# A change to a kernel

A Trainium2 kernel in raw Bass. Each change is traced through the code before it is run; then its result is given, and at the end why.

## The inputs

The reference program's inputs, by name, type and shape:

~~~text
x: float32 [32, 64, 256]
ctx_2048: float32 [32, 64, 256]
L0_xattn_Wh: float32 [2, 128, 128]
L0_xattn_wg_w: float32 [256, 256]
L0_xattn_wo_w: float32 [256, 256]
L0_xattn_gn_gamma: float32 [256]
L0_xattn_gn_beta: float32 [256]
L0_ffn_gate_w: float32 [16, 256]
L0_ffn_w_gate: float32 [16, 176, 256]
L0_ffn_w_up: float32 [16, 176, 256]
L0_ffn_w_down: float32 [16, 256, 176]
L1_ffn_gate_w: float32 [16, 256]
L1_ffn_expert_up_w: float32 [16, 352, 256]
L1_ffn_expert_down_w: float32 [16, 256, 176]
L1_ffn_shared_up_w: float32 [704, 256]
L1_ffn_shared_down_w: float32 [256, 352]
~~~

## The kernel

This version passes the check below. Parts that the changes do not touch are left out, as marked.

~~~python
from contextlib import ExitStack
import numpy as np
import concourse.bass as bass
from concourse import mybir
F32 = mybir.dt.float32
F32R = mybir.dt.float32r
BF16 = mybir.dt.bfloat16
ALU = mybir.AluOpType
ACT = mybir.ActivationFunctionType
AX = mybir.AxisListType.X
P = 128
B, S, D = 32, 64, 256
TOK = B * S
NT = TOK // P
DK = D // P
BLK = 512
NBLK = TOK // BLK
TPB = BLK // P
E = 16
HID = 176
SHARED = 352
EXPERT_SLABS = E * HID // P
NM = (EXPERT_SLABS, -(-(E * HID + SHARED) // P))
ROWS = 16
HALF = P // ROWS
HALF_SLABS = HID // ROWS
TOPK = (6, 4)
GROUPS, TOPG = 4, 2
HEADS, HD = 16, 16
RH = 2
PAIRS = HEADS // 2
HPH = HEADS // DK
SPREAD_ACT = 4
VW = 2 * (HD + 1)
WCOLS = 3 * DK * P
LN_EPS, GN_EPS = 1e-5, 1e-3
MASKED = -10000.0
RAW, UNROLL = 4, 4
PREP_STEPS = 13
STATS_FROM = 9
PREP_FROM = (7, 6)
PIECES = 2
def retention_mixture_layers(nc, x_d, ctxT_d, ctxV_d, wh_d, wg_d, wo_d, gamma_d, beta_d, router_d,
# ... lines 44 to 46 left out
    with ExitStack() as ctx:
        def sb(name, shape, dt=F32):
            return ctx.enter_context(nc.sbuf_tensor(name, shape, dt))
        def sem(name):
            return ctx.enter_context(nc.semaphore(name))
        x = sb("x", [P, NT, D])
        ident = sb("ident", [P, P])
        identb = sb("identb", [P, P], BF16)
        mean_var = sb("mean_var", [P, 4, NT, 2])
# ... lines 56 to 59 left out
        xn = sb("xn", [P, 2, 2, D])
        x_hi = sb("x_hi", [P, 2, DK, BLK], F32R)
        x_lo = sb("x_lo", [P, 2, DK, BLK], F32R)
        big = sb("big", [P, 4 * TOK])
        xT = big[:, 0:DK * TOK].rearrange("p (k n) -> p k n", k=DK)
# ... lines 65 to 67 left out
        ctxV = sb("ctxV", [P, B, PAIRS, HD])
        val_buf = sb("val_buf", [P, B * PAIRS * VW])
        kT = val_buf[:, 0:DK * TOK].rearrange("p (k n) -> p k n", k=DK)
        vals = val_buf[:, :].rearrange("p (b i w) -> p b i w", b=B, i=PAIRS)
        work = sb("work", [P, 8 * BLK])
        def pair_of(at, width):
            return work[:, at:at + 2 * width].rearrange("p (s n) -> p s n", s=2)
        vt, gate, gate_g, gate_b, yn, wy, wyT = (pair_of(2 * D * n, D) for n in range(7))
        sg, sgc, h = (pair_of(2 * BLK * n, BLK) for n in range(3))
        ysb = pair_of(6 * BLK, BLK)
        probs, probsT = (pair_of(4 * BLK * n, 2 * BLK) for n in range(2))
        free_at = [DK * TOK]
        def until_values(width):
            free_at[0] += width
            return val_buf[:, free_at[0] - width:free_at[0]]
        wh = until_values(RH * P).rearrange("p (h n) -> p h n", h=RH)
        wg = until_values(DK * D).rearrange("p (k n) -> p k n", k=DK)
        wo = until_values(DK * D).rearrange("p (k n) -> p k n", k=DK)
        gamma = until_values(D)
# ... lines 87 to 96 left out
        head_mask = sb("head_mask", [P, HPH])
        cbig = sb("cbig", [P, BLK], BF16)
        floor = sb("floor", [P, S])
        smax = sb("smax", [P, 2, HEADS])
# ... lines 101 to 112 left out
        top = sb("top", [P, TPB, 8])
        gcand = sb("gcand", [P, TPB, GROUPS + 8 - TOPG])
        gleft = sb("gleft", [P, TPB, GROUPS + 8 - TOPG])
        gmask = sb("gmask", [P, TPB, GROUPS])
        cw = sb("cw", [P, TPB, E])
        cwp = sb("cwp", [P, TPB, P], BF16)
        cwT = sb("cwT", [P, BLK], BF16)
        weights = sb("weights", [P, 2, E // HALF, BLK])
        one = sb("one", [P, BLK])
        w_raw = sb("w_raw", [P, RAW, WCOLS])
        sel = sb("sel", [P, E // HALF, P], BF16)
        w_hi = sb("w_hi", [P, 2, WCOLS], F32R)
        w_lo = sb("w_lo", [P, 2, WCOLS], F32R)
        h_hi = sb("h_hi", [P, 2, BLK], F32R)
        h_lo = sb("h_lo", [P, 2, BLK], F32R)
        psum = ctx.enter_context(nc.psum_tensor("psum", [P, 8, 512], F32))
        bank = [psum[:, i, :] for i in range(8)]
        prep_bank = bank[5]
        def xn_of(ln, t):
            return xn[:, t // 2 % 2 if ln == 0 else ln % 2, t % 2]
        def tr_bank(ln, t):
            if ln == 0:
                return bank[t % 4][:, 0:D]
            if ln == 2:
                return bank[0][:, 0:D]
            return bank[0][:, D:2 * D] if (ln, t // TPB) == (3, 0) else prep_bank[:, 0:D]
        def sum_bank(b):
            return psum[:, 6:8, :] if b + 1 < NBLK else psum[:, 2:4, :]
        def logits_at(ln, j):
            at = bank[1] if (ln, j) == (3, 0) else prep_bank
            return at[:, PAIRS * VW:PAIRS * VW + TPB * 2 * E].rearrange("p (t k e) -> p t k e", t=TPB, k=2)
        def cwT_at(ln, j):
            if (ln, j) == (3, 0):
                return bank[0].bitcast(BF16)[:, BLK:2 * BLK]
            return prep_bank.bitcast(BF16)[:, 0:BLK]
        x_in = [sem(f"x_in{j}") for j in range(NBLK)]
        ctx_in = [sem(f"ctx_in{j}") for j in range(NBLK)]
        ident_in, consts_in, wh_in, attw_in, vals_in = (
            sem(n) for n in ("ident_in", "consts_in", "wh_in", "attw_in", "vals_in"))
        var_ready, rstd_ready, xn_ready, tr_done, tr_evac = (
            [sem(f"{n}{ln}") for ln in range(4)]
            for n in ("var_ready", "rstd_ready", "xn_ready", "tr_done", "tr_evac"))
        memset_done, tr_hi = sem("memset_done"), sem("tr_hi")
        q_done, k_done, q_evac, k_evac, ret_scores, ret_attn, ret_dup, ret_diag = (
            sem(n) for n in ("q_done", "k_done", "q_evac", "k_evac", "ret_scores", "ret_attn", "ret_dup", "ret_diag"))
        v_done, v_evac, g_done, g_relu, gates_ready, o_done, gn_var, gn_ready, wy_ready, wyT_done, wyT_evac, \
            proj_done, x_added = (sem(n) for n in (
                "v_done", "v_evac", "g_done", "g_relu", "gates_ready", "o_done", "gn_var", "gn_ready", "wy_ready",
                "wyT_done", "wyT_evac", "proj_done", "x_added"))
        router_split, logits_done, z_ready, ez_ready, cwp_ready, cwT_done, cwT_evac, weights_done, weights_ready = (
            sem(n) for n in ("router_split", "logits_done", "z_ready", "ez_ready", "cwp_ready", "cwT_done", "cwT_evac",
                             "weights_done", "weights_ready"))
        w_in = [sem(f"w_in{j}") for j in range(RAW)]
        up_hi, down_hi, up_split, down_split, gate_done, up_done, down_done = (
            sem(n) for n in ("up_hi", "down_hi", "up_split", "down_split", "gate_done", "up_done", "down_done"))
        silu_ready, sgc_ready, h_ready, h_hi_ready, h_lo_ready, y_evac, yT_done, y_added = (
            sem(n) for n in ("silu_ready", "sgc_ready", "h_ready", "h_hi_ready", "h_lo_ready", "y_evac",
                             "yT_done", "y_added"))
        keys_act, keys_pool, vals_clear, vals_ready, s_done, s_evac, smax_ready, shifted, probs_ready, pT_done, \
            pT_evac, pv_done, att_added = (sem(n) for n in (
                "keys_act", "keys_pool", "vals_clear", "vals_ready", "s_done", "s_evac", "smax_ready", "shifted",
                "probs_ready", "pT_done", "pT_evac", "pv_done", "att_added"))
        dve_chain, pool_chain, out_done = sem("dve_chain"), sem("pool_chain"), sem("out_done")
        STEPS = NBLK * sum(NM)
        def blocks(layer):
            return [(b, layer * NBLK * NM[0] + b * NM[layer]) for b in range(NBLK)]
        def over_steps(eng, layer, first, step):
            turns = (EXPERT_SLABS - PREP_STEPS - 1) // UNROLL
            peel = EXPERT_SLABS - 1 - turns * UNROLL
            for m in range(peel):
                step(first + m, m, first + m)
            with eng.Fori(0, turns) as turn:
                for u in range(UNROLL):
                    m = turn * UNROLL + (peel + u)
                    step(m + first, m, first + peel + u)
            for m in range(EXPERT_SLABS - 1, NM[layer]):
                step(first + m, m, first + m)
        def piece_of(k):
            n = B // (PIECES * NBLK)
            return slice(n * k, n * (k + 1))
        def keys_of(t, head):
            return keys[:, t % 2, :, :, head], ctxT[:, :, P * t:P * (t + 1)].rearrange("p g (b s) -> p g b s", b=2)
        def preparation(layer, b, m):
            return (2 * layer + 1, b + 1) if isinstance(m, int) and m < PREP_STEPS and b + 1 < NBLK else None
        def at_least(eng, semaphore, value):
            if not isinstance(value, int) or value > 0:
                eng.wait_ge(semaphore, value)
        block = ctx.enter_context(nc.Block())
        @block.sync
        def _(sp):
            sp.dma_start(ident[:], identf_d).then_inc(ident_in, 16)
            for j in range(NBLK):
                sp.dma_start(x[:, TPB * j:TPB * (j + 1), :],
                             x_d[BLK * j:BLK * (j + 1), :].rearrange("(t p) d -> p t d", p=P)).then_inc(x_in[j], 16)
                if j == 0:
                    sp.dma_start(wh, wh_d).then_inc(wh_in, 16)
                cols = slice(BLK * j, BLK * (j + 1))
                sp.dma_start(ctxT[:, :, cols], ctxT_d[:, :, cols]).then_inc(ctx_in[j], 16)
            for dst, src in ((wg, wg_d), (wo, wo_d), (gamma, gamma_d), (beta, beta_d),
                             (dmask, dmask_d), (dup, dup_d)):
                sp.dma_start(dst, src).then_inc(attw_in, 16)
            for dst, src in ((identb[:], identb_d), (sel[:], sel_d), (router[:], router_d),
                             (head_mask[:], head_mask_d), (cbig[:], cbig_d), (floor[:], floor_d)):
                sp.dma_start(dst, src).then_inc(consts_in, 16)
            sp.dma_start(ctxV[:].rearrange("p b i d -> p (b i d)"), ctxV_d).then_inc(vals_in, 16)
            def store(b):
                sp.wait_ge(y_added, NBLK + b + 1)
                sp.dma_start(out_d[BLK * b:BLK * (b + 1), :].rearrange("(t p) d -> p t d", p=P),
                             x[:, TPB * b:TPB * (b + 1), :]).then_inc(out_done, 16)
            def load(n, m, s):
                at_least(sp, down_split, n - (RAW - 1))
                sp.dma_start(w_raw[:, s % RAW, :], w_of[m]).then_inc(w_in[s % RAW], 16)
            for layer in range(2):
                w_of = w_d[layer]
                for b, first in blocks(layer):
                    over_steps(sp, layer, first, load)
                    if layer == 1 and b > 0:
                        store(b - 1)
            store(NBLK - 1)
            sp.wait_ge(out_done, 16 * NBLK)
        @block.gpsimd
        def _(pool):
            count = [0]
            def chain(ins):
                count[0] += 1
                ins.then_inc(pool_chain, 1)
                pool.wait_ge(pool_chain, count[0])
            def norm_scale(ln, j):
                t = slice(TPB * j, TPB * (j + 1))
                pool.wait_ge(var_ready[ln], j + 1)
                chain(pool.tensor_scalar(var_eps[:, ln, t], mean_var[:, ln, t, 1], LN_EPS, None, ALU.add))
                pool.tensor_tensor(rstd[:, ln, t], var_eps[:, ln, t], minus_half[:, t], ALU.pow).then_inc(rstd_ready[ln], 1)
            chain(pool.memset(minus_half[:], -0.5))
            pool.memset(attn_diag, 0.0).then_inc(memset_done, 1)
            for k in range(8 - TOPK[1]):
                pool.memset(cand[:, :, E + k:E + k + 1], 2.0 + k).then_inc(memset_done, 1)
            for k in range(8 - TOPG):
                pool.memset(gcand[:, :, GROUPS + k:GROUPS + k + 1], 2.0 + k).then_inc(memset_done, 1)
            pool.memset(cwp[:], 0.0).then_inc(memset_done, 1)
            pool.memset(one[:], 1.0).then_inc(memset_done, 1)
            for j in range(NBLK):
                norm_scale(0, j)
            pool.wait_ge(attw_in, 16 * 6)
            for t in range(NT):
                p = t % 2
                if t in (PREP_FROM[0], PREP_FROM[0] + TPB):
                    norm_scale(1, (t - PREP_FROM[0]) // TPB)
                pool.wait_ge(g_relu, t + 1)
                at_least(pool, wy_ready, t - 1)
                pool.tensor_tensor(gate_g[:, p], gate[:, p], gamma, ALU.mult)
                pool.tensor_tensor(gate_b[:, p], gate[:, p], beta, ALU.mult).then_inc(gates_ready, 1)
                pool.wait_ge(gn_var, t + 1)
                chain(pool.tensor_scalar(gn_ve[:, p:p + 1], gn_mv[:, p, 1:2], GN_EPS, None, ALU.add))
                pool.tensor_tensor(gn_rstd[:, p:p + 1], gn_ve[:, p:p + 1], minus_half[:, 0:1],
                                   ALU.pow).then_inc(gn_ready, 1)
            def split_up(n, s):
                q, r, up = s % 2, s % RAW, slice(0, 2 * DK * P)
                pool.wait_ge(up_hi, n + 1)
                pool.tensor_tensor(w_lo[:, q, up], w_raw[:, r, up], w_hi[:, q, up], ALU.subtract) \
                    .then_inc(up_split, 1)
            def split_down(n, s):
                q, r, down = s % 2, s % RAW, slice(2 * DK * P, WCOLS)
                pool.wait_ge(down_hi, n + 1)
                pool.tensor_tensor(w_lo[:, q, down], w_raw[:, r, down], w_hi[:, q, down], ALU.subtract) \
                    .then_inc(down_split, 1)
            def values_piece(b, k):
                a, piece = k % 2, PIECES * b + k // 2
                rows, at, seqs = slice(S * a, S * (a + 1)), a * (HD + 1), piece_of(piece)
                pool.wait_ge(vals_clear, piece + 1)
                pool.wait_ge(vals_in, 16)
                pool.tensor_copy(vals[rows, seqs, :, at:at + HD], ctxV[rows, seqs]).then_inc(vals_ready, 1)
                pool.wait_ge(vals_ready, 2 * PIECES * b + k + 1)
            split_up(0, 0)
            for layer in range(2):
                for b, first in blocks(layer):
                    def step(n, m, s):
                        if not (isinstance(n, int) and n == STEPS - 1):
                            split_up(n + 1, s + 1)
                        split_down(n, s)
                        if isinstance(m, int) and m == EXPERT_SLABS - 1 and b + 2 < NBLK:
                            norm_scale(2 * layer + 1, b + 2)
                        if layer == 0 and isinstance(m, int) and 9 <= m < 9 + 2 * PIECES:
                            pool.wait_ge(down_split, n + 1)
                            values_piece(b, m - 9)
                    over_steps(pool, layer, first, step)
                if layer == 0:
                    def spread(t):
                        at_least(pool, s_done, t - 1)
                        for head in range(SPREAD_ACT, HPH):
                            dst, src = keys_of(t, head)
                            mask = head_mask[:, head:head + 1].unsqueeze(2).unsqueeze(3).broadcast_to([P, DK, 2, S])
                            last = pool.tensor_tensor(dst, src, mask, ALU.mult)
                        last.then_inc(keys_pool, 1)
# ... lines 306 to 319 left out
        def _(act):
            def high(ln, t):
                act.wait_ge(tr_done[ln], t + 1)
                cols = slice(P * (t % TPB), P * (t % TPB + 1))
                act.copy(x_hi[:, t // TPB % 2, :, cols],
                         tr_bank(ln, t).rearrange("p (k n) -> p k n", k=DK)).then_inc(tr_hi, 1)
            def router_exp(ln, j):
                act.wait_ge(z_ready, NBLK * (ln // 2) + j + 1)
                act.activation(ez[:], z[:], ACT.Exp).then_inc(ez_ready, 1)
            def combine_weights(ln, j):
                act.wait_ge(cwT_done, NBLK * (ln // 2) + j + 1)
                at_least(act, weights_done, NBLK * (ln // 2) + j)
                act.copy(cwT[:], cwT_at(ln, j)).then_inc(cwT_evac, 1)
            def spread_weights(ln, j):
                act.wait_ge(weights_done, NBLK * (ln // 2) + j + 1)
                act.copy(weights[:, j % 2], psum[:, 4:6, :]).then_inc(weights_ready, 1)
            def prepare(ln, j, m):
                if 1 <= m < 1 + TPB:
                    high(ln, TPB * j + m - 1)
                if m == 5:
                    router_exp(ln, j)
                if m == 11:
                    combine_weights(ln, j)
                if m == 12:
                    spread_weights(ln, j)
            def prepare_rest(ln, begin):
                for m in range(begin, PREP_STEPS):
                    prepare(ln, 0, m)
            def up_high(n, s):
                q, r, up = s % 2, s % RAW, slice(0, 2 * DK * P)
                act.wait_ge(w_in[r], (n - r) * (16 // RAW) + 16)
                at_least(act, up_done, n - 1)
                act.copy(w_hi[:, q, up], w_raw[:, r, up]).then_inc(up_hi, 1)
            for t in range(NT):
                act.wait_ge(tr_done[0], t + 1)
                act.copy(xT[:, :, P * t:P * (t + 1)],
                         tr_bank(0, t).rearrange("p (k n) -> p k n", k=DK)).then_inc(tr_evac[0], 1)
                if t % TPB == TPB - 1:
                    for n in range(RH * (t // TPB), RH * (t // TPB + 1)):
                        act.wait_ge(k_done, n + 1)
                        act.copy(kT[:, n % RH, BLK * (n // RH):BLK * (n // RH + 1)], bank[4 + n % 2]).then_inc(k_evac, 1)
            for i in range(NT + 3):
                if i < NT:
                    act.wait_ge(v_done, i + 1)
                    at_least(act, o_done, i - 1)
                    act.copy(vt[:, i % 2], bank[3][:, 0:D]).then_inc(v_evac, 1)
                    act.wait_ge(g_done, i + 1)
                    at_least(act, gates_ready, i - 1)
                    act.activation(gate[:, i % 2], bank[2][:, 0:D], ACT.Relu).then_inc(g_relu, 1)
                if i >= 3:
                    j = i - 3
                    act.wait_ge(wyT_done, j + 1)
                    at_least(act, proj_done, j - 1)
                    act.copy(wyT[:, j % 2], bank[4][:, 0:D]).then_inc(wyT_evac, 1)
                if PREP_FROM[0] < i:
                    prepare(1, 0, i - PREP_FROM[0] - 1)
                if i == NT // 2:
                    up_high(0, 0)
            def spread(t):
                at_least(act, s_done, t - 1)
                for head in range(SPREAD_ACT):
                    dst, src = keys_of(t, head)
                    last = act.activation(dst, src, ACT.Copy, scale=head_mask[:, head:head + 1])
                last.then_inc(keys_act, 1)
            def mixture(layer):
                def sum_to_sbuf(b, through):
                    act.wait_ge(down_done, through)
                    at_least(act, yT_done, NBLK * layer + b)
                    act.copy(ysb, psum[:, 6:8, :]).then_inc(y_evac, 1)
                for b, first in blocks(layer):
                    def step(n, m, s):
                        q, r, down = s % 2, s % RAW, slice(2 * DK * P, WCOLS)
                        if isinstance(m, int) and m == 1 and b > 0:
                            sum_to_sbuf(b - 1, first)
                        if not (isinstance(n, int) and n == STEPS - 1):
                            up_high(n + 1, s + 1)
                        act.wait_ge(gate_done, n + 1)
                        at_least(act, sgc_ready, n - 1)
                        act.activation(sg[:, q], bank[q], ACT.Silu).then_inc(silu_ready, 1)
                        at_least(act, down_done, n - 1)
                        act.copy(w_hi[:, q, down], w_raw[:, r, down]).then_inc(down_hi, 1)
                        if preparation(layer, b, m) and m != 5:
                            prepare(*preparation(layer, b, m), m)
                        act.wait_ge(h_ready, n + 1)
                        act.copy(h_hi[:, q], h[:, q]).then_inc(h_hi_ready, 1)
                        if preparation(layer, b, m) and m == 5:
                            prepare(*preparation(layer, b, m), m)
                    over_steps(act, layer, first, step)
                if layer == 0:
                    spread(0)
                sum_to_sbuf(NBLK - 1, first + NM[layer])
            prepare_rest(1, PREP_STEPS - 2)
            mixture(0)
            def queries(t):
                act.wait_ge(tr_done[2], t + 1)
                at_least(act, s_done, t - 1)
                act.copy(q_t[:, t % 2], tr_bank(2, t).rearrange("p (k n) -> p k n", k=DK)).then_inc(tr_evac[2], 1)
            queries(0)
            for i in range(NT + 2):
                if i >= 2:
                    j = i - 2
                    act.wait_ge(pT_done, j + 1)
                    at_least(act, pv_done, j - 1)
                    act.copy(probsT[:, j % 2], psum[:, 2:4, :].rearrange("p k n -> p (k n)")).then_inc(pT_evac, 1)
                if i + 1 < NT:
                    spread(i + 1)
# ... lines 426 to 434 left out
        def _(dve):
            count = [0]
            def chain(ins):
                count[0] += 1
                ins.then_inc(dve_chain, 1)
                dve.wait_ge(dve_chain, count[0])
            def norm_stats(ln, j):
                for t in range(TPB * j, TPB * (j + 1)):
                    last = dve.bn_stats(stats[:, t, :], x[:, t, :])
                chain(last)
                for t in range(TPB * j, TPB * (j + 1)):
                    last = dve.bn_aggr(mean_var[:, ln, t, :], stats[:, t, :])
                last.then_inc(var_ready[ln], 1)
            def tile_stats(ln, t):
                chain(dve.bn_stats(stats[:, t, :], x[:, t, :]))
                last = dve.bn_aggr(mean_var[:, ln, t, :], stats[:, t, :])
                if t % TPB == TPB - 1:
                    last.then_inc(var_ready[ln], 1)
            def normalise(ln, t):
                if t % TPB == 0:
                    dve.wait_ge(rstd_ready[ln], t // TPB + 1)
                at_least(dve, tr_done[ln], t - (1 if ln else 3))
                dve.tensor_scalar(xn_of(ln, t), x[:, t, :], mean_var[:, ln, t, 0:1], rstd[:, ln, t:t + 1],
                                  ALU.subtract, ALU.mult).then_inc(xn_ready[ln], 1)
            def split_routers():
                whole = router[:].rearrange("p (k e) -> p k e", e=E)
                chain(dve.tensor_copy(router_parts[:, :, 0], whole))
                dve.tensor_tensor(router_parts[:, :, 1], whole, router_parts[:, :, 0].bitcast(F32),
                                  ALU.subtract).then_inc(router_split, 1)
            def low(ln, t):
                dve.wait_ge(tr_hi, NT * (ln // 2) + t + 1)
                part, cols = t // TPB % 2, slice(P * (t % TPB), P * (t % TPB + 1))
                dve.tensor_tensor(x_lo[:, part, :, cols], tr_bank(ln, t).rearrange("p (k n) -> p k n", k=DK),
                                  x_hi[:, part, :, cols].bitcast(F32), ALU.subtract).then_inc(tr_evac[ln], 1)
            def over(a, n=E):
                return a.unsqueeze(2).broadcast_to([P, TPB, n])
            def router_shift(ln, j):
                dve.wait_ge(logits_done, NBLK * (ln // 2) + j + 1)
                chain(dve.tensor_copy(z[:], logits_at(ln, j)[:, :, 0]))
                chain(dve.tensor_tensor(z[:], z[:], logits_at(ln, j)[:, :, 1], ALU.add))
                chain(dve.tensor_reduce(zmax[:], z[:], AX, ALU.max))
                dve.tensor_tensor(z[:], z[:], over(zmax[:]), ALU.subtract).then_inc(z_ready, 1)
            scores = cand[:, :, 0:E]
            def router_softmax(ln, j):
                layer = ln // 2
                dve.wait_ge(ez_ready, NBLK * layer + j + 1)
                chain(dve.tensor_reduce(zsum[:], ez[:], AX, ALU.add))
                chain(dve.reciprocal(zrec[:], zsum[:]))
                chain(dve.tensor_tensor(scores, ez[:], over(zrec[:]), ALU.mult))
# ... lines 484 to 499 left out
            def router_choose(ln, j):
                layer = ln // 2
                width = E + 8 - TOPK[layer]
                for t in range(TPB):
                    last = dve.max(top[:, t, :], cand[:, t, 0:width])
                chain(last)
                for t in range(TPB):
                    last = dve.match_replace(left[:, t, 0:width], top[:, t, :], cand[:, t, 0:width], 0.0)
                chain(last)
                chain(dve.tensor_tensor(cw[:], scores, left[:, :, 0:E], ALU.subtract))
            def router_norm(ln, j):
                if ln // 2 == 1:
                    chain(dve.tensor_reduce(zsum[:], cw[:], AX, ALU.add))
                    chain(dve.tensor_scalar(zsum[:], zsum[:], 1e-20, None, ALU.add))
                    chain(dve.reciprocal(zrec[:], zsum[:]))
                    chain(dve.tensor_tensor(cw[:], cw[:], over(zrec[:]), ALU.mult))
            def weight_parts(ln, j):
                at_least(dve, cwT_done, NBLK * (ln // 2) + j)
                parts = [cwp[:, :, E * k:E * (k + 1)] for k in range(3)]
                chain(dve.tensor_copy(parts[0], cw[:]))
                chain(dve.tensor_tensor(z[:], cw[:], parts[0], ALU.subtract))
                chain(dve.tensor_copy(parts[1], z[:]))
                dve.tensor_tensor(parts[2], z[:], parts[1], ALU.subtract).then_inc(cwp_ready, 1)
            router_stages = (router_softmax, router_groups, router_choose, router_norm, weight_parts)
            def prepare(ln, j, m):
                if 1 <= m < 1 + TPB:
                    low(ln, TPB * j + m - 1)
                if m < TPB:
                    normalise(ln, TPB * j + m)
                if m == 5:
                    router_shift(ln, j)
                for at, stage in enumerate(router_stages):
                    if m == 6 + at:
                        stage(ln, j)
            for j in range(NBLK):
# ... lines 535 to 538 left out
                        normalise(0, t)
            for t in range(NT - TPB, NT):
                normalise(0, t)
            for n in range(RH * NBLK):
                hd, j = n // NBLK, n % NBLK
                dve.wait_ge(q_done, n + 1)
                dve.tensor_copy(qT[:, hd, BLK * j:BLK * (j + 1)], bank[2 + n % 2]).then_inc(q_evac, 1)
            dve.wait_ge(consts_in, 16 * 6)
            split_routers()
            dve.wait_ge(memset_done, 13)
            dve.wait_ge(ret_scores, 1)
            dve.wait_ge(attw_in, 16 * 6)
            chain(dve.tensor_tensor(decayed, bank[6][0:S, 0:RH * S], dmask, ALU.mult))
            chain(dve.scalar_tensor_tensor(out=attn, in0=decayed, scalar=-1.0, in1=decayed, op0=ALU.mult, op1=ALU.max))
            dve.tensor_scalar(attn, attn, 1.0, None, ALU.max).then_inc(ret_attn, 1)
            dve.wait_ge(ret_dup, 1)
            for a in range(2):
                rows = slice(S * a, S * (a + 1))
                last = dve.tensor_copy(attn_diag[rows, :, rows],
                                       bank[7][rows, 0:RH * S].rearrange("p (h s) -> p h s", h=RH))
            last.then_inc(ret_diag, 1)
            for i in range(NT + 3):
                if 1 <= i <= NT:
# ... lines 562 to 568 left out
                    chain(dve.tensor_tensor(wy[:, p], yn[:, p], gate_g[:, p], ALU.mult))
                    dve.tensor_tensor(wy[:, p], wy[:, p], gate_b[:, p], ALU.add).then_inc(wy_ready, 1)
                if i < NT:
                    p = i % 2
# ... lines 573 to 576 left out
                if i >= 3:
                    j = i - 3
                    dve.wait_ge(proj_done, j + 1)
                    dve.tensor_tensor(x[:, j, :], x[:, j, :], bank[6 + j % 2][:, 0:D], ALU.add).then_inc(x_added, 1)
                if PREP_FROM[0] - TPB <= i < PREP_FROM[0] + TPB:
                    tile = i - (PREP_FROM[0] - TPB)
                    dve.wait_ge(x_added, tile + 1)
                    tile_stats(1, tile)
                if PREP_FROM[0] <= i:
                    prepare(1, 0, i - PREP_FROM[0])
            def clear_values(piece):
                seqs = piece_of(piece)
                chain(dve.memset(vals[:, seqs], 0.0))
                for a in range(2):
                    rows, at = slice(S * a, S * (a + 1)), a * (HD + 1) + HD
                    last = dve.memset(vals[rows, seqs, :, at:at + 1], 1.0)
                last.then_inc(vals_clear, 1)
            def mixture(layer):
                def weight_of(b, m):
                    if not isinstance(m, int):
                        return weights[:, b % 2, 1]
                    return weights[:, b % 2, m // HALF_SLABS] if m < EXPERT_SLABS else one[:]
                def add_sum(b):
                    dve.wait_ge(yT_done, NBLK * layer + b + 1)
                    xs = x[:, TPB * b:TPB * (b + 1), :].rearrange("p (k t) d -> p k (t d)", k=2)
                    dve.tensor_tensor(xs, xs, sum_bank(b), ALU.add).then_inc(y_added, 1)
                for b, first in blocks(layer):
                    def step(n, m, s):
                        q = s % 2
                        if isinstance(m, int) and m == 1 and b > 0:
                            add_sum(b - 1)
                        dve.wait_ge(silu_ready, n + 1)
                        if isinstance(m, int) and m == 0:
                            dve.wait_ge(weights_ready, NBLK * layer + b + 1)
                        dve.tensor_tensor(sgc[:, q], sg[:, q], weight_of(b, m), ALU.mult).then_inc(sgc_ready, 1)
                        dve.wait_ge(up_done, n + 1)
                        dve.wait_ge(sgc_ready, n + 1)
                        dve.tensor_tensor(h[:, q], sgc[:, q], bank[2 + q], ALU.mult).then_inc(h_ready, 1)
                        if preparation(layer, b, m):
                            prepare(*preparation(layer, b, m), m)
                        if isinstance(m, int) and 0 <= m - STATS_FROM < TPB and b + 2 < NBLK:
                            tile_stats(2 * layer + 1, TPB * (b + 2) + m - STATS_FROM)
                        if layer == 0 and isinstance(m, int) and m in (7, 9):
                            clear_values(PIECES * b + (m - 7) // 2)
                        dve.wait_ge(h_hi_ready, n + 1)
                        at_least(dve, down_done, n - 1)
                        dve.tensor_tensor(h_lo[:, q], h[:, q], h_hi[:, q].bitcast(F32), ALU.subtract) \
                           .then_inc(h_lo_ready, 1)
                    over_steps(dve, layer, first, step)
                if layer == 0:
                    norm_stats(2, 0)
                    for t in range(2):
                        normalise(2, t)
                add_sum(NBLK - 1)
                if layer == 0:
                    for t in range(TPB, TPB + 2):
                        tile_stats(2, t)
                dve.wait_ge(y_added, NBLK * (layer + 1))
            mixture(0)
            def heads(t):
                return probs[:, t % 2].rearrange("p (h k) -> p h k", h=HEADS)
            for i in range(NT + 2):
                if i < NT:
# ... lines 640 to 644 left out
                    at_least(dve, pT_done, i - 1)
                    src = psum[:, 4 + 2 * (i % 2):6 + 2 * (i % 2), :].rearrange("p k (h s) -> p (k h) s", s=S)
                    dve.scalar_tensor_tensor(out=heads(i), in0=src, scalar=HD ** -0.5,
                                             in1=floor[:].unsqueeze(1).broadcast_to([P, HEADS, S]),
# ... lines 649 to 651 left out
                if i >= 2:
# ... lines 653 to 656 left out
                    chain(dve.tensor_tensor(onorm[:, j % 2].rearrange("p (h d) -> p h d", d=HD), o[:, :, 0:HD],
                                            orec[:, j % 2].unsqueeze(2).broadcast_to([P, HEADS, HD]), ALU.mult))
                    dve.tensor_tensor(x[:, j, :], x[:, j, :], onorm[:, j % 2], ALU.add).then_inc(att_added, 1)
                if PREP_FROM[1] - TPB <= i < PREP_FROM[1] + TPB:
                    tile = i - (PREP_FROM[1] - TPB)
                    dve.wait_ge(att_added, tile + 1)
                    tile_stats(3, tile)
                if PREP_FROM[1] <= i:
                    prepare(3, 0, i - PREP_FROM[1])
# ... lines 666 to 668 left out
        def _(pe):
            def transposes(ln, t):
                pe.wait_ge(xn_ready[ln], t + 1)
                if ln % 2 == 1 and t % TPB == 0:
                    at_least(pe, weights_ready, NBLK * (ln // 2) + t // TPB)
                at_least(pe, tr_evac[ln], t if ln else t - 3)
                for k in range(DK):
                    last = pe.transpose(tr_bank(ln, t)[:, P * k:P * (k + 1)],
                                        xn_of(ln, t)[:, P * k:P * (k + 1)], ident[:])
                last.then_inc(tr_done[ln], 1)
            def three(out, a, b, start, stop):
                pe.matmul(out, a[0], b[0], start=start, stop=False)
                pe.matmul(out, a[0], b[1], start=False, stop=False)
                return pe.matmul(out, a[1], b[0], start=False, stop=stop)
            def logits(ln, t):
                layer, j, i = ln // 2, t // TPB, t % TPB
                pe.wait_ge(tr_evac[ln], t + 1)
                tile = slice(P * i, P * (i + 1))
                out = logits_at(ln, j)[:, i]
                w = [router_parts[:, layer * DK + k] for k in range(DK)]
                pe.matmul(out, x_hi[:, j % 2, 0, tile], w[0], start=True, stop=False)
                for k in range(DK):
                    pe.matmul(out[:, 0], x_lo[:, j % 2, k, tile], w[k][:, 0], start=False, stop=False)
                last = pe.matmul(out, x_hi[:, j % 2, 1, tile], w[1], start=False, stop=True)
                if i == TPB - 1:
                    last.then_inc(logits_done, 1)
            def combine_weights(ln, j):
                pe.wait_ge(cwp_ready, NBLK * (ln // 2) + j + 1)
                for t in range(TPB):
                    last = pe.transpose(cwT_at(ln, j)[:, P * t:P * (t + 1)], cwp[:, t, :], identb[:])
                last.then_inc(cwT_done, 1)
            def spread_weights(ln, j):
                pe.wait_ge(cwT_evac, NBLK * (ln // 2) + j + 1)
                for g in range(E // HALF):
                    last = pe.matmul(bank[4 + g], sel[:, g, :], cwT[:], start=True, stop=True)
                last.then_inc(weights_done, 1)
            def prepare(ln, j, m):
                if 2 <= m < 2 + TPB:
                    logits(ln, TPB * j + m - 2)
                if 1 <= m < 1 + TPB:
                    transposes(ln, TPB * j + m - 1)
                if m == 11:
                    combine_weights(ln, j)
                if m == 12:
                    spread_weights(ln, j)
            def prepare_rest(ln, begin):
                for m in range(begin, PREP_STEPS):
                    prepare(ln, 0, m)
            pe.wait_ge(ident_in, 16)
            for t in range(NT):
                transposes(0, t)
                if t % TPB == TPB - 1:
# ... lines 721 to 723 left out
                    for hd in range(RH):
                        n = RH * j + hd
                        at_least(pe, k_evac, n - 1)
                        pe.matmul(bank[4 + n % 2], wh[:, hd, :], ctxT[:, hd, BLK * j:BLK * (j + 1)], start=True,
                                  stop=True).then_inc(k_done, 1)
            pe.wait_ge(tr_evac[0], NT)
            for n in range(RH * NBLK):
                hd, cols = n // NBLK, slice(BLK * (n % NBLK), BLK * (n % NBLK + 1))
                at_least(pe, q_evac, n - 1)
                pe.matmul(bank[2 + n % 2], wh[:, hd, :], xT[:, hd, cols], start=True, stop=True).then_inc(q_done, 1)
            pe.wait_ge(q_evac, RH * NBLK)
            pe.wait_ge(k_evac, RH * NBLK)
# ... lines 736 to 741 left out
            def values_and_gate(i):
                tile = slice(P * i, P * (i + 1))
                for hd in range(RH):
                    last = pe.transpose(bank[3][:, P * hd:P * (hd + 1)], kT[:, hd, tile], ident[:])
                last.then_inc(v_done, 1)
                pe.wait_ge(attw_in, 16 * 6)
                at_least(pe, g_relu, i)
                for k in range(DK):
                    last = pe.matmul(bank[2][:, 0:D], xT[:, k, tile], wg[:, k, :], start=k == 0, stop=k == DK - 1)
                last.then_inc(g_done, 1)
            values_and_gate(0)
            pe.wait_ge(ret_attn, 1)
            pe.matmul(bank[7][:, 0:RH * S], dup, attn, start=True, stop=True).then_inc(ret_dup, 1)
            for i in range(NT + 4):
                if 1 <= i <= NT:
# ... lines 757 to 760 left out
                    for hd in range(RH):
                        last = pe.matmul(bank[p][:, P * hd:P * (hd + 1)], attn_diag[:, hd, :],
                                         vt[:, p, P * hd:P * (hd + 1)], start=True, stop=True)
                    last.then_inc(o_done, 1)
                if 0 < i < NT:
                    values_and_gate(i)
                if 3 <= i < NT + 3:
# ... lines 768 to 770 left out
                    for k in range(DK):
                        last = pe.transpose(bank[4][:, P * k:P * (k + 1)], wy[:, p, P * k:P * (k + 1)], ident[:])
                    last.then_inc(wyT_done, 1)
                if 4 <= i:
                    p = (i - 4) % 2
                    pe.wait_ge(wyT_evac, i - 3)
                    at_least(pe, x_added, i - 5)
                    for k in range(DK):
                        last = pe.matmul(bank[6 + p][:, 0:D], wyT[:, p, P * k:P * (k + 1)], wo[:, k, :],
                                         start=k == 0, stop=k == DK - 1)
                    last.then_inc(proj_done, 1)
                if PREP_FROM[0] < i:
                    prepare(1, 0, i - PREP_FROM[0] - 1)
            def mixture(layer):
                def sum_transposed(b):
                    pe.wait_ge(y_evac, NBLK * layer + b + 1)
                    for t in range(TPB):
                        for k in range(DK):
                            at = D * (t % 2) + P * k
                            last = pe.transpose(sum_bank(b)[:, t // 2, at:at + P], ysb[:, k, P * t:P * (t + 1)], ident[:])
                    last.then_inc(yT_done, 1)
                for b, first in blocks(layer):
                    def up(n, m, s):
                        q, r = s % 2, s % RAW
                        pe.wait_ge(up_split, n + 1)
                        def half(out, base):
                            for k in range(DK):
                                w = slice(base + P * k, base + P * (k + 1))
                                last = three(out, (w_hi[:, q, w], w_lo[:, q, w]),
                                             (x_hi[:, b % 2, k], x_lo[:, b % 2, k]), k == 0, k == DK - 1)
                            return last
                        if layer == 1 and b == 0 and isinstance(m, int) and m == 1:
                            pe.wait_ge(att_added, NT)
                        at_least(pe, silu_ready, n - 1)
                        half(bank[q], 0).then_inc(gate_done, 1)
                        if isinstance(m, int) and m == 1 and b > 0:
                            sum_transposed(b - 1)
                        if preparation(layer, b, m):
                            prepare(*preparation(layer, b, m), m)
                        at_least(pe, h_ready, n - 1)
                        half(bank[2 + q], DK * P).then_inc(up_done, 1)
                    def down(n, s, start, stop):
                        q = s % 2
                        pe.wait_ge(down_split, n + 1)
                        pe.wait_ge(h_lo_ready, n + 1)
                        for k in range(DK):
                            w = slice(2 * DK * P + P * k, 2 * DK * P + P * (k + 1))
                            last = three(bank[6 + k], (w_hi[:, q, w], w_lo[:, q, w]), (h_hi[:, q], h_lo[:, q]),
                                         start, stop)
                        last.then_inc(down_done, 1)
                    def step(n, m, s):
                        up(n, m, s)
                        if isinstance(m, int) and m == 1:
                            at_least(pe, y_added, NBLK * layer + b)
                        if not isinstance(m, int) or m > 0:
                            down(n - 1, s - 1, isinstance(m, int) and m == 1, False)
                        elif b > 0:
                            down(n - 1, s - 1, False, True)
                    over_steps(pe, layer, first, step)
                down(first + NM[layer] - 1, first + NM[layer] - 1, False, True)
                sum_transposed(NBLK - 1)
            prepare_rest(1, PREP_STEPS - 1)
            mixture(0)
            transposes(2, 0)
            for i in range(NT + 2):
                if i < NT:
                    p = i % 2
                    pe.wait_ge(keys_act, i + 1)
                    pe.wait_ge(keys_pool, i + 1)
                    pe.wait_ge(tr_evac[2], i + 1)
                    at_least(pe, s_evac, i - 1)
                    for g in range(DK):
                        out = bank[4 + 2 * p + g]
                        pe.matmul(out, identb[:], cbig[:], start=True, stop=False, skip_group_check=True)
                        for b in range(2):
                            q = slice(S * b, S * (b + 1))
                            last = pe.matmul(out[q], q_t[:, p, g, q],
                                             keys[:, p, g, b].rearrange("p h s -> p (h s)"), start=False, stop=True,
                                             skip_group_check=True)
                    last.then_inc(s_done, 1)
                at_least(pe, tr_evac[3], min(i - PREP_FROM[1] - 1, TPB))
# ... lines 852 to 858 left out
                if i >= 2:
# ... lines 860 to 866 left out
                    for b in range(2):
                        for n in range(PAIRS):
                            q = slice(P * n + S * b, P * n + S * (b + 1))
                            last = pe.matmul(bank[1][S * b:S * (b + 1), VW * n:VW * (n + 1)], probsT[:, p, q],
                                             vals[:, 2 * j + b, n, :], start=True, stop=True)
                    last.then_inc(pv_done, 1)
                if 1 <= i - PREP_FROM[1] < 1 + TPB:
# ... lines 874 to 886 left out
def masks():
    f = np.float32
    gam = (1.0 - f(2.0) ** (-5.0 - np.arange(RH, dtype=f))).astype(f)
    at = np.arange(S, dtype=f)
# ... lines 891 to 902 left out
    masked = np.tile(masked, (2, HPH))
# ... lines 904 to 908 left out
def by_slab(w):
    return w.reshape(E // HALF, HALF, HALF_SLABS, ROWS, D).transpose(0, 2, 1, 3, 4).reshape(E * HID, D)
def slabs(gate, up, down):
    n = gate.shape[0] // P
    parts = [w.reshape(n, P, DK, P).transpose(0, 3, 2, 1).reshape(n, P, DK * P) for w in (gate, up)]
    return np.ascontiguousarray(np.concatenate(parts + [down.reshape(n, P, D)], 2))
def kernel(**inputs):
# ... lines 916 to 947 left out
    aps = [nc.dram_tensor(k, v.shape, mybir.dt.from_np(v.dtype), kind="ExternalInput").ap()
           for k, v in arrays.items()]
    out = nc.dram_tensor("out", (TOK, D), F32, kind="ExternalOutput").ap()
# ... lines 951 to 954 left out
~~~

## The check

Each version is built for the chip and then run in the instruction-level simulator with its race detector on. The run must end, and the outputs must be finite and agree with the reference within bounds. A version can fail by a data race, a semaphore race, a deadlock, NaN or inf, wrong values, a read of memory that it has not written, or a refusal by the build. The simulator fills memory that was never written with NaN and refuses most reads of bytes that still belong to an earlier tile.

## Change 1, to the kernel above

~~~diff
--- before.py
+++ after.py
@@ -74,7 +74,6 @@
             return work[:, at:at + 2 * width].rearrange("p (s n) -> p s n", s=2)
         vt, gate, gate_g, gate_b, yn, wy, wyT = (pair_of(2 * D * n, D) for n in range(7))
         sg, sgc, h = (pair_of(2 * BLK * n, BLK) for n in range(3))
-        ysb = pair_of(6 * BLK, BLK)
         probs, probsT = (pair_of(4 * BLK * n, 2 * BLK) for n in range(2))
         free_at = [DK * TOK]
         def until_values(width):
@@ -119,6 +118,7 @@
         cwT = sb("cwT", [P, BLK], BF16)
         weights = sb("weights", [P, 2, E // HALF, BLK])
         one = sb("one", [P, BLK])
+        zeros = sb("zeros", [P, P], BF16)
         w_raw = sb("w_raw", [P, RAW, WCOLS])
         sel = sb("sel", [P, E // HALF, P], BF16)
         w_hi = sb("w_hi", [P, 2, WCOLS], F32R)
@@ -136,8 +136,6 @@
             if ln == 2:
                 return bank[0][:, 0:D]
             return bank[0][:, D:2 * D] if (ln, t // TPB) == (3, 0) else prep_bank[:, 0:D]
-        def sum_bank(b):
-            return psum[:, 6:8, :] if b + 1 < NBLK else psum[:, 2:4, :]
         def logits_at(ln, j):
             at = bank[1] if (ln, j) == (3, 0) else prep_bank
             return at[:, PAIRS * VW:PAIRS * VW + TPB * 2 * E].rearrange("p (t k e) -> p t k e", t=TPB, k=2)
@@ -165,9 +163,8 @@
         w_in = [sem(f"w_in{j}") for j in range(RAW)]
         up_hi, down_hi, up_split, down_split, gate_done, up_done, down_done = (
             sem(n) for n in ("up_hi", "down_hi", "up_split", "down_split", "gate_done", "up_done", "down_done"))
-        silu_ready, sgc_ready, h_ready, h_hi_ready, h_lo_ready, y_evac, yT_done, y_added = (
-            sem(n) for n in ("silu_ready", "sgc_ready", "h_ready", "h_hi_ready", "h_lo_ready", "y_evac",
-                             "yT_done", "y_added"))
+        silu_ready, sgc_ready, h_ready, h_hi_ready, h_lo_ready, y_added = (
+            sem(n) for n in ("silu_ready", "sgc_ready", "h_ready", "h_hi_ready", "h_lo_ready", "y_added"))
         keys_act, keys_pool, vals_clear, vals_ready, s_done, s_evac, smax_ready, shifted, probs_ready, pT_done, \
             pT_evac, pv_done, att_added = (sem(n) for n in (
                 "keys_act", "keys_pool", "vals_clear", "vals_ready", "s_done", "s_evac", "smax_ready", "shifted",
@@ -250,6 +247,7 @@
                 pool.memset(gcand[:, :, GROUPS + k:GROUPS + k + 1], 2.0 + k).then_inc(memset_done, 1)
             pool.memset(cwp[:], 0.0).then_inc(memset_done, 1)
             pool.memset(one[:], 1.0).then_inc(memset_done, 1)
+            pool.memset(zeros[:], 0.0).then_inc(memset_done, 1)
             for j in range(NBLK):
                 norm_scale(0, j)
             pool.wait_ge(attw_in, 16 * 6)
@@ -382,15 +380,9 @@
                     last = act.activation(dst, src, ACT.Copy, scale=head_mask[:, head:head + 1])
                 last.then_inc(keys_act, 1)
             def mixture(layer):
-                def sum_to_sbuf(b, through):
-                    act.wait_ge(down_done, through)
-                    at_least(act, yT_done, NBLK * layer + b)
-                    act.copy(ysb, psum[:, 6:8, :]).then_inc(y_evac, 1)
                 for b, first in blocks(layer):
                     def step(n, m, s):
                         q, r, down = s % 2, s % RAW, slice(2 * DK * P, WCOLS)
-                        if isinstance(m, int) and m == 1 and b > 0:
-                            sum_to_sbuf(b - 1, first)
                         if not (isinstance(n, int) and n == STEPS - 1):
                             up_high(n + 1, s + 1)
                         act.wait_ge(gate_done, n + 1)
@@ -407,7 +399,6 @@
                     over_steps(act, layer, first, step)
                 if layer == 0:
                     spread(0)
-                sum_to_sbuf(NBLK - 1, first + NM[layer])
             prepare_rest(1, PREP_STEPS - 2)
             mixture(0)
             def queries(t):
@@ -545,7 +536,7 @@
                 dve.tensor_copy(qT[:, hd, BLK * j:BLK * (j + 1)], bank[2 + n % 2]).then_inc(q_evac, 1)
             dve.wait_ge(consts_in, 16 * 6)
             split_routers()
-            dve.wait_ge(memset_done, 13)
+            dve.wait_ge(memset_done, 14)
             dve.wait_ge(ret_scores, 1)
             dve.wait_ge(attw_in, 16 * 6)
             chain(dve.tensor_tensor(decayed, bank[6][0:S, 0:RH * S], dmask, ALU.mult))
@@ -596,15 +587,15 @@
                     if not isinstance(m, int):
                         return weights[:, b % 2, 1]
                     return weights[:, b % 2, m // HALF_SLABS] if m < EXPERT_SLABS else one[:]
-                def add_sum(b):
-                    dve.wait_ge(yT_done, NBLK * layer + b + 1)
+                def add_sum(b, through):
+                    dve.wait_ge(down_done, through)
                     xs = x[:, TPB * b:TPB * (b + 1), :].rearrange("p (k t) d -> p k (t d)", k=2)
-                    dve.tensor_tensor(xs, xs, sum_bank(b), ALU.add).then_inc(y_added, 1)
+                    dve.tensor_tensor(xs, xs, psum[:, 6:8, :], ALU.add).then_inc(y_added, 1)
                 for b, first in blocks(layer):
                     def step(n, m, s):
                         q = s % 2
                         if isinstance(m, int) and m == 1 and b > 0:
-                            add_sum(b - 1)
+                            add_sum(b - 1, first)
                         dve.wait_ge(silu_ready, n + 1)
                         if isinstance(m, int) and m == 0:
                             dve.wait_ge(weights_ready, NBLK * layer + b + 1)
@@ -627,7 +618,7 @@
                     norm_stats(2, 0)
                     for t in range(2):
                         normalise(2, t)
-                add_sum(NBLK - 1)
+                add_sum(NBLK - 1, first + NM[layer])
                 if layer == 0:
                     for t in range(TPB, TPB + 2):
                         tile_stats(2, t)
@@ -782,13 +773,6 @@
                 if PREP_FROM[0] < i:
                     prepare(1, 0, i - PREP_FROM[0] - 1)
             def mixture(layer):
-                def sum_transposed(b):
-                    pe.wait_ge(y_evac, NBLK * layer + b + 1)
-                    for t in range(TPB):
-                        for k in range(DK):
-                            at = D * (t % 2) + P * k
-                            last = pe.transpose(sum_bank(b)[:, t // 2, at:at + P], ysb[:, k, P * t:P * (t + 1)], ident[:])
-                    last.then_inc(yT_done, 1)
                 for b, first in blocks(layer):
                     def up(n, m, s):
                         q, r = s % 2, s % RAW
@@ -803,8 +787,6 @@
                             pe.wait_ge(att_added, NT)
                         at_least(pe, silu_ready, n - 1)
                         half(bank[q], 0).then_inc(gate_done, 1)
-                        if isinstance(m, int) and m == 1 and b > 0:
-                            sum_transposed(b - 1)
                         if preparation(layer, b, m):
                             prepare(*preparation(layer, b, m), m)
                         at_least(pe, h_ready, n - 1)
@@ -813,10 +795,16 @@
                         q = s % 2
                         pe.wait_ge(down_split, n + 1)
                         pe.wait_ge(h_lo_ready, n + 1)
-                        for k in range(DK):
-                            w = slice(2 * DK * P + P * k, 2 * DK * P + P * (k + 1))
-                            last = three(bank[6 + k], (w_hi[:, q, w], w_lo[:, q, w]), (h_hi[:, q], h_lo[:, q]),
-                                         start, stop)
+                        if start:
+                            for i in (6, 7):
+                                pe.matmul(bank[i], zeros[:], cbig[:], start=True, stop=False, skip_group_check=True)
+                        w = slice(2 * DK * P, WCOLS)
+                        for t in range(TPB):
+                            tile, out = slice(P * t, P * (t + 1)), bank[6 + t // 2][:, D * (t % 2):D * (t % 2 + 1)]
+                            pe.matmul(out, h_hi[:, q, tile], w_hi[:, q, w], start=False, stop=False, skip_group_check=True)
+                            pe.matmul(out, h_hi[:, q, tile], w_lo[:, q, w], start=False, stop=False, skip_group_check=True)
+                            last = pe.matmul(out, h_lo[:, q, tile], w_hi[:, q, w], start=False, stop=stop,
+                                             skip_group_check=True)
                         last.then_inc(down_done, 1)
                     def step(n, m, s):
                         up(n, m, s)
@@ -828,7 +816,6 @@
                             down(n - 1, s - 1, False, True)
                     over_steps(pe, layer, first, step)
                 down(first + NM[layer] - 1, first + NM[layer] - 1, False, True)
-                sum_transposed(NBLK - 1)
             prepare_rest(1, PREP_STEPS - 1)
             mixture(0)
             transposes(2, 0)
@@ -839,6 +826,8 @@
                     pe.wait_ge(keys_pool, i + 1)
                     pe.wait_ge(tr_evac[2], i + 1)
                     at_least(pe, s_evac, i - 1)
+                    if i == 1:
+                        pe.wait_ge(y_added, NBLK)
                     for g in range(DK):
                         out = bank[4 + 2 * p + g]
                         pe.matmul(out, identb[:], cbig[:], start=True, stop=False, skip_group_check=True)
~~~

### Trace

1. Hunks in order.
- `ysb` (columns 3072 to 4095 of `work`) is removed.
- `zeros`, `[P, P]` BF16, 256 bytes per partition, is added.
- `sum_bank` is removed, and with it the use of banks 2 and 3 for the last block's sum.
- Semaphores `y_evac` and `yT_done` are removed.
- Pool gains a memset of `zeros` with an increment of `memset_done`; DVE waits for 14 instead of 13.
- Act loses `sum_to_sbuf` (two call sites).
- DVE `add_sum(b, through)` waits on `down_done` and reads `psum[:, 6:8, :]`.
- PE loses `sum_transposed` (two call sites). `down` swaps its operands and opens banks 6 and 7 with a zero matmul.
- PE gains `pe.wait_ge(y_added, NBLK)` at `i == 1` of attention.

2. Constants. TOK = 2048, NBLK = 4, TPB = 4, EXPERT_SLABS = 16·176/128 = 22, NM = (22, 25). In `over_steps`, turns = (22-13-1)//4 = 2 and peel = 13. So m = 0..12 are Python integers, 13..20 run in the loop, and 21 onward are integers again. The test `isinstance(m, int) and m == 1` therefore fires in the peeled part.

3. Memset count. `attn_diag` gives 1, `cand` gives 8-4 = 4, `gcand` gives 8-2 = 6, and `cwp` and `one` give 2: 13 in all. `zeros` makes 14. DVE waits for 14, the full total, so no subset of increments can meet it.

4. Are `zeros` and `cbig` written before PE reads them? DVE passes `consts_in` 96 and `memset_done` 14, then issues the instruction that increments `ret_attn`. PE executes `pe.wait_ge(ret_attn, 1)` before its retention loop and long before `mixture(0)`. Both buffers are ordered through that chain. The values of `cbig` are made in left-out lines of `masks`/`kernel`; in the printed code it is a BF16 addend to scores that must stay finite, so zero times it is zero.

5. Meaning of the new `down`. Slab weights for down are `down.reshape(n, P, D)`: hidden row on the partition, 256 output columns in 512..767. The stationary operand is `h_hi[:, q, tile]`, [128 hidden, 128 tokens]; the moving one is `w_hi[:, q, w]`, [128 hidden, 256]. `lhsT.T @ rhs` is [128 tokens, 256]. Output for t = 0..3: bank 6 columns 0, bank 6 columns 256, bank 7 columns 0, bank 7 columns 256. The view `"p (k t) d -> p k (t d)"` with k=2 puts tile t at k = t//2, column 256·(t%2)+d. Layouts agree, and token p of tile t lies on partition p in `x` as the load states. The three products hi·hi, hi·lo and lo·hi are the same set as before.

6. Do the two groups in one bank spoil each other? The Trainium skill's PSUM page says `first_mm` clears the bits of the whole 2 KiB bank in the written quadrants, and a matmul without it adds where the bit is set. The zero matmul covers 512 columns and 128 partitions with start=True, leaving zeros and all bits set. Every later one has start=False. Had each t used start=True, t=1 would have cleared the bits of t=0; the code does not. No other PE write touches banks 6 and 7 during a block: up uses 0 to 3, `prep_bank` is 5, `spread_weights` uses 4 and 5. On the last slab, stop=True is given for all four column ranges.

7. Operand legality. Zero matmul: BF16 with BF16, 128 stationary columns, 512 moving, one bank. The others: F32R with F32R, N=256, output half a bank. `h_hi` and `h_lo` are written as F32R by act and DVE; the weights likewise as F32R, by act and Pool. The DVE add has one PSUM tensor input and one in SBUF, fp32 output in SBUF.

8. Block change, b = 1 of layer 0, first = 22. PE at n=22 (m=0) runs up(22), then down(21, False, True), making `down_done` 22. DVE at n=23 (m=1) runs `add_sum(0, 22)`, waits for 22, reads banks 6 and 7, and raises `y_added` to 1. PE at n=23 runs up(23), then waits `y_added` >= 1, then down(22) with the zero matmul. The read is finished before the clear.
Can this wait on itself? down(21) needs `h_lo_ready` 22, given by DVE at n=21. up(22) needs `silu_ready` 21 and `h_ready` 21. Within up(23) PE needs `silu_ready` 22, `xn_ready[1]` from `normalise` at DVE m=0, and `h_ready` 22: all before DVE's m=1 step. No cycle. At m=2, DVE's h_lo for n=24 needs `down_done` 23, which needs `y_added` 1 and `h_lo_ready` 23.

9. Last block, layer 0: first = 66, through = 88. The trailing down(87) raises `down_done` to 88. DVE after its steps runs `norm_stats(2, 0)`, normalises tiles 0 and 1 (tile 1 waits for `tr_done[2]` 0, hence nothing), then `add_sum(3, 88)`. PE needs nothing from that to finish down(87).
Banks afterwards: `transposes(2, 0)` writes bank 0. Its last reader is act's Silu, before `h_lo_ready` 88, which down(87) waited for. Attention i=0 writes banks 4 and 5, last read by act for `weights_ready`, long passed. Attention i=1 writes banks 6 and 7; `at_least(pe, s_evac, 0)` emits nothing. Is DVE's read of 6 and 7 still open? The added `pe.wait_ge(y_added, NBLK)` stands before the matmuls and closes this. DVE does not need scores of tile 1 before `add_sum(3)`, so it cannot hang.

10. Layer 1, first = 88. At m=1 PE waits `att_added` 16 and `y_added` 4 before the zero matmul, so attention's scores in banks 6 and 7 have been consumed. The last through is 88·2 - 88 + ... ; corrected: `blocks(1)` gives first = 88 + 25b, last 163, through 188, equal to the total of `down_done`. `store(3)` waits `y_added` 8.

11. Layer 0, b=0: the first zero matmul meets banks 6 and 7 after the projections. `h_lo_ready` 1 comes from DVE after all its `x_added` reads, and down(0) waits for it.

12. What did the waits removed from act protect? In a step at m=1 act still waits `down_done` n-1 = first. After `mixture(0)` it goes to `queries(0)`, waiting `tr_done[2]` 1. The tensor engine page states matmuls complete in program order, so that transpose's increment follows down(87). `spread(1)`, which has no `s_done` wait, comes after `queries(0)`. `spread(0)` already stood before the removed wait. Could `probsT` (columns 2048 to 4095 of `work`) overwrite live data? It covers `h`; act writes it only after `pT_done` 1, past DVE's last use of `h`. `ysb` has no user left.

13. Operand reuse in `down`. The last t's matmul carries `down_done`; matmuls complete in order, so writers of `h_lo` and the down half of `w_hi` waiting at n-1 are safe for slot q.
`x` visibility on DVE: `norm_stats(2, 0)` reads tiles 0 to 3 written by `add_sum(0)`. DVE has since waited on `down_done` values raised after PE's `y_added` wait. `tile_stats(2, 4)` reads block 1 by the same route.

14. Weighing. No fault was found in order, layout, bits or counts. The riskiest new access is PE's write of banks 6 and 7 at attention i=1 against DVE's late `add_sum(3)`, closed by `pe.wait_ge(y_added, NBLK)`; next is the shared bank in `down`, closed by the single zero matmul with start=True. What remains is unseen lines and builder checks. The forecast is a pass.

Verdict before the run: it passes the check (chance of passing: 90 in 100).

### Result

The version passed the check. It also gave the right result on a Trainium2 chip.

## Why change 1 passed

A near version failed with a data race:

~~~text
PsumBankConflict: PSUM bank conflict (core 0): PE WRITE(psum) and the earlier DVE READ(psum) both use PSUM bank 6, partitions 0-31, and nothing orders them: the earlier instruction is DVE instruction #605 and engine PE is only synchronized with DVE instructions through #604.
Prior Instruction I-5493 : DVE TensorTensor wait:S[down_done]>=88 out=[dt.float32@x_set+3072:[[4096, 128], [1, 1024]]] in=[dt.float32@x_set+3072:[[4096, 128], [1, 1024]], dt.float32@psum_set+3072:[[4096, 128], [1, 1024]]] op=AluOpType.add  update:S[y_added]++1
[cut]
~~~

From that version to this one:

~~~diff
--- before.py
+++ after.py
@@ -827,4 +827,6 @@
                     pe.wait_ge(tr_evac[2], i + 1)
                     at_least(pe, s_evac, i - 1)
+                    if i == 1:
+                        pe.wait_ge(y_added, NBLK)
                     for g in range(DK):
                         out = bank[4 + 2 * p + g]
~~~

The weakest place is the end of `mixture(0)`. The last `add_sum(NBLK - 1, first + NM[layer])` now has DVE read banks 6 and 7 itself, after `down_done` 88. Attention tile 1 has p = 1, so `out = bank[4 + 2 * p + g]` is bank 6, then 7. For that tile `at_least(pe, s_evac, i - 1)` has value 0 and emits nothing.

The near version lacks only `if i == 1: pe.wait_ge(y_added, NBLK)`. Its message names DVE #605, waiting `down_done` >= 88 and updating `y_added`, and a PE write to bank 6, with PE synchronized only through #604. The PE instruction is not named; it is likely the `identb`/`cbig` matmul of tile 1. The fourth `y_added` increment comes from that add, so the wait orders the read before the write.

In the kernel before the change, act copied banks 6 and 7 to `ysb`, PE waited `y_evac` in `sum_transposed`, and DVE read the last sum from banks 2 and 3.

The deciding rule is the PSUM page's: two engines may not touch one bank and quadrant at once. The message applies it. Within `down`, one full-width zero matmul per bank with `start=True` sets the bits once, so the two column halves accumulate without clearing each other.

The trace in hindsight. The forecast was right. Step 9 decided it: it reached tile 1's write to banks 6 and 7, saw that `s_evac` 0 waits for nothing, and closed the overlap with the added `y_added` wait, exactly the line whose absence fails in the near version. Step 10 broke off a sum and corrected it to 88 + 25b, last first 163, through 188, which recounts. Step 4 inferred that `cbig` is finite, since its contents are made in left-out lines; the correct results, in the simulator and on a chip, settle that doubt. Step 11's reading of the first zero matmul and step 12's account of the waits removed from act agree with the pass.

To carry over. When a change makes another engine the last reader of a PSUM bank, find the next phase's first write to that bank and check that something orders it behind the new reader's read, such as a wait on the new reader's own increment, especially where the usual buffer wait has value 0 on its first trips.
